# A change to a kernel

A Trainium2 kernel in raw Bass. Each change is traced through the code before it is run; then its result is given, and at the end why.

## The kernel

This version passes the check below. Parts that the changes do not touch are left out, as marked.

~~~python
from contextlib import ExitStack
import concourse.bass as bass
from concourse import mybir
ALU = mybir.AluOpType
ACT = mybir.ActivationFunctionType
F32 = mybir.dt.float32
U32 = mybir.dt.uint32
I32 = mybir.dt.int32
BF16 = mybir.dt.bfloat16
AX_X = mybir.AxisListType.X
P = 128
CONSTS = (("ident", 128), ("headmask", 6), ("vmask", 192), ("iota", 8), ("blocks_from", 5), ("earlier", 64),
          ("block", 17), ("no_token", 5), ("before", 128), ("alternate", 37))
def vit_block(nc, x, cls_tok, tok_w, tok_b, pos_emb, w_attn, b_attn, w_proj, b_proj, w_mem, b_mem, w_alpha, b_alpha,
              memory, v_w, v_b, gate_w, gate_b, w1, b1, w2, b2, out_w, out_b, bk_scale, consts, out):
    B, IMG, _, CH = x.shape
    PDIM, D = tok_w.shape
    GRID = 6
    PATCH = IMG // GRID
    NP_ = GRID * GRID
    S = NP_ + 1
    N = B * S
    N2 = N // 2
    NH, DH = 12, 16
    M = memory.shape[1]
    E, _, F = w1.shape
    H = D // 2
    HH = NH // 2
    T = -(-N // P)
    ROWS = [min(P, N - P * t) for t in range(T)]
    ROW = CH * PATCH
    IH = 2
    CK = PDIM // P
    GW = GRID
    NB = (2 * N - E) // P + E
    NW = 3
    FM = F // P
    U = B // 2
    with ExitStack() as ctx:
        def sb(name, shape, dt=F32):
            return ctx.enter_context(nc.sbuf_tensor(name, shape, dt))
        def sem(name):
            return ctx.enter_context(nc.semaphore(name))
        ps = ctx.enter_context(nc.psum_tensor("ps", [P, 8, 512], F32))
        psf = ps[:, :, :].rearrange("p a b -> p (a b)")
        at = 0
# ... lines 47 to 50 left out
        cst = sb("cst", [P, at])
        def const(name, rows=P):
            return cst[0:rows, named[name][0]:named[name][1]]
        ident = const("ident")
        headmask = const("headmask")
        vmask = const("vmask", 2 * S)
        early = sb("early", [P, 2 * PATCH * IMG * CH])
# ... lines 58 to 71 left out
        xT = sb("xT", [H + 1, 2, N])
        xr = sb("xr", [H + 1, 2, B, 2, S])
        wa = sb("wa", [H + 1, 2, 3 * D])
        q = sb("q", [H, 2, N + 64])
        mid = sb("mid", [P, 2 * HH * N])
        kd = mid[0:H, :].rearrange("p (m j n) -> p m j n", m=2, j=HH)
        xg = mid[:, 0:NB * D].rearrange("p (b n) -> p b n", b=NB)
        mf = sb("mf", [M, D])
        mT = sb("mT", [H + 1, 2, M])
        wm = sb("wm", [H + 1, 2, 2 * D])
        mkd = sb("mkd", [H, 2, HH, M])
        mvz = sb("mvz", [M, NH, 32])
        NE_ = 4
        Eb = sb("Eb", [P, NE_, 512])
# ... lines 86 to 88 left out
        NPT = 3
        PTs = sb("PTs", [P, NPT, 512])
        vbd = sb("vbd", [2 * S, 2, 2, D])
        aT = sb("aT", [H, 2, N])
        a1T = sb("a1T", [H + 1, 2, N])
        wal = sb("wal", [H + 1, 4, D])
        th = sb("th", [H, 2, N])
        fT = sb("fT", [H + 1, 2, N])
        wp = sb("wp", [H + 1, 2, D])
        gv = sb("gv", [H + 1, 2, E])
        vw = sb("vw", [H + 1, 2, 1])
# ... lines 100 to 140 left out
        R = E + 3
# ... lines 142 to 144 left out
        W1 = early[0:H + 1, 0:NW * 2 * F].rearrange("p (w a f) -> p w a f", w=NW, a=2)
        W2 = early[:, NW * 2 * F:NW * 2 * F + NW * FM * D].rearrange("p (w m n) -> p w m n", w=NW, m=FM)
        XT = sb("XT", [H + 1, 2, 2, P])
# ... lines 148 to 151 left out
        xs_dram = nc.dram_tensor("slots_in", [NB * P, D], F32).ap()
        ys_dram = nc.dram_tensor("slots_out", [NB * P, D], F32).ap()
# ... lines 154 to 162 left out
        s_set = sem("pool_setup")
        s_sel = sem("selector_ready")
# ... lines 165 to 168 left out
        s_mkc = sem("memory_keys_spread")
        s_mvc = sem("memory_values_spread")
        s_xp = sem("patch_rows_gathered")
        s_xr = sem("tokens_repeated")
# ... lines 173 to 179 left out
        s_ve = sem("variance_plus_eps")
        s_rstd = sem("rstd_ready")
# ... lines 182 to 185 left out
        s_qc = sem("queries_copied")
        s_k = sem("keys_summed")
        s_kc_a = sem("keys_spread_by_act")
        s_kc_v = sem("keys_spread_by_dve")
        s_v = sem("values_summed")
        s_vc = sem("values_masked")
# ... lines 192 to 199 left out
        s_tpc = sem("probs_transposed_copied")
        s_o = sem("heads_summed")
        s_oc = {kind: sem(f"heads_copied_{kind}") for kind in ("self", "mem")}
        s_al = sem("alpha_summed")
        s_th = sem("tanh_ready")
        s_df = sem("differences_ready")
        s_fu = sem("fused_products")
# ... lines 207 to 247 left out
        UNITS = []
# ... lines 249 to 251 left out
        NU = len(UNITS)
        PT0 = []
        k = 0
        for kind, _, _ in UNITS:
            PT0.append(k)
            k += 2 if kind == "self" else 1
        SELF = [i for i in range(NU) if UNITS[i][0] == "self"]
        assert sum(1 for kind, _, _ in UNITS if kind == "mem") == 3 * T
        S_BANK, PT_BANK, O_BANK, V_BANK = [0, 1], [2, 3, 4], {"self": 5, "mem": 6}, 7
        def unit_shape(i):
            kind, a, _ = UNITS[i]
            return (P, NH, S) if kind == "self" else (ROWS[a], 4, M)
        def unit_tile(buf, i):
            m, nh, w = unit_shape(i)
            return buf[0:m, 0:nh * w].rearrange("p (h w) -> p h w", h=nh)
        @block.sync
        def _(sp):
            xv = x.rearrange("b (g i) j c -> (b g) i (j c)", i=PATCH)
            sp.dma_start(cst[:, :], consts).then_inc(s_cst, 16)
            for ih in range(IH):
                sp.dma_start(xs[:, 8 * ih:8 * ih + 8, :], xv[:, 8 * ih:8 * ih + 8, :]).then_inc(s_x[ih], 16)
            sp.dma_start(wt[:, :, :], tok_w.rearrange("(c p) n -> p c n", p=P)).then_inc(s_wt, 16)
            def halves(dst, src, s):
                sp.dma_start(dst, src.rearrange("(a p) n -> p a n", p=H)).then_inc(s, 16)
            def row(dst, src, s):
                sp.dma_start(dst, src.rearrange("(a n) -> a n", a=1)).then_inc(s, 16)
            halves(wa[0:H, :, :], w_attn, s_wat)
            row(wa[H:H + 1, 1, :], b_attn, s_wat)
            halves(wal[0:H, :, :], w_alpha, s_wal)
            row(wal[H:H + 1, 3, :], b_alpha, s_wal)
            halves(wp[0:H, :, :], w_proj, s_wal)
            row(wp[H:H + 1, 1, :], b_proj, s_wal)
            halves(gv[0:H, :, :], gate_w, s_gw)
            row(gv[H:H + 1, 1, :], gate_b, s_gw)
            for m in range(2):
                sp.dma_start(vw[0:H, m, :], v_w.rearrange("(p a) -> p a", a=1)[H * m:H * m + H]).then_inc(s_gw, 16)
            sp.dma_start(vw[H:H + 1, 1, :], v_b).then_inc(s_gw, 16)
            sp.dma_start(ow[0:E, :], b2).then_inc(s_ow, 16)
            sp.dma_start(ow[E:E + 2, :], out_w).then_inc(s_ow, 16)
            row(ow[E + 2:E + 3, :], out_b, s_ow)
            sp.wait_ge(s_set, 9)
            sp.dma_start(bk[E:R, :], bk_scale.rearrange("(a n) -> a n", a=1).broadcast_to([3, D])).then_inc(s_ow, 16)
            def load_weights(b):
                w = b % NW
                e = nc.sync.value_load(ebi[0:1, b:b + 1], min_val=0, max_val=E - 1)
                if b >= NW:
                    sp.wait_ge(s_y, b - NW + 1)
                sp.dma_start(W1[0:H, w, :, :], w1[bass.DynSlice(e, 1)].rearrange("e (a p) f -> p (e a) f", p=H)).then_inc(s_w[w], 16)
                sp.dma_start(W1[H:H + 1, w, 1, :], b1[bass.DynSlice(e, 1)]).then_inc(s_w[w], 16)
                sp.dma_start(W2[:, w, :, :], w2[bass.DynSlice(e, 1)].rearrange("e (m p) n -> p (e m) n", p=P)).then_inc(s_w[w], 16)
            def store_outputs(b):
                sp.wait_ge(s_yc, b + 1)
                sp.dma_start(ys_dram[P * b:P * b + P, :], ysb[:, b % 3, :]).then_inc(s_yo[b % 3], 16)
            sp.wait_ge(s_eb, 1)
            for b in range(3):
                load_weights(b)
            sp.wait_ge(s_sct, 16 * 2 * T)
            for n, (b0, b1_) in enumerate(((0, 2), (2, NB))):
                sp.dma_start(xg[:, b0:b1_, :], xs_dram[P * b0:P * b1_, :].rearrange("(b p) n -> p b n", p=P)).then_inc(s_xg[n], 16)
            for b in range(3, NB):
                load_weights(b)
                store_outputs(b - 3)
            for b in range(NB - 3, NB):
                store_outputs(b)
            of = out.rearrange("b s d -> (b s) d")
            for t in range(T):
                sp.wait_ge(s_fin, 2 * (t + 1))
                sp.dma_start(of[P * t:P * t + ROWS[t], :], acc[0:ROWS[t], t, :]).then_inc(s_out, 16)
            sp.wait_ge(s_out, 16 * T)
        @block.gpsimd
        def _(pool):
            def fill(dst, value):
                pool.memset(dst, value).then_inc(s_set, 1)
# ... lines 325 to 330 left out
            fill(mv[:, :, :], 1.0)
            fill(pT[:, :, :, 0:1], 0.0)
            fill(bk[:, :], 1.0)
            pool.dma_start(mf[:, :], memory[0]).then_inc(s_mem, 16)
            pool.dma_start(wm[0:H, :, :], w_mem.rearrange("(a p) n -> p a n", p=H)).then_inc(s_mem, 16)
            pool.dma_start(wm[H:H + 1, 1, :], b_mem.rearrange("(a n) -> a n", a=1)).then_inc(s_mem, 16)
            pool.dma_start(pc[0:1, :], cls_tok[0]).then_inc(s_pos, 16)
            pool.dma_start(pc[1:S, :], pos_emb).then_inc(s_pos, 16)
            pool.dma_start(bb[1:S, :], tok_b.rearrange("(a n) -> a n", a=1).broadcast_to([NP_, D])).then_inc(s_pos, 16)
            fill(eps[:, :], 1e-5)
            fill(half[:, :], -0.5)
            fill(a1T[:, :, :], 1.0)
# ... lines 343 to 351 left out
            pool.wait_ge(s_set, 21)
            pool.dma_start(xs_dram.rearrange("(b p) n -> p b n", p=P), zero[:, None, :].broadcast_to([P, NB, D])).then_inc(s_zs, 16)
            pool.wait_ge(s_cst, 16)
            pool.tensor_copy(sel[:, :, :], ident[0:S, None, 0:S].broadcast_to([S, B, S])).then_inc(s_sel, 1)
            pool.wait_ge(s_pos, 48)
            pool.tensor_tensor(pc[:, :], pc[:, :], bb[:, :], ALU.add).then_inc(s_pc, 1)
            def rstd_of(n):
                pool.wait_ge(s_ag, T * (n + 1))
                pool.tensor_tensor(rstd[:, :], mv[:, :, 1], eps[:, :], ALU.add).then_inc(s_ve, 1)
                pool.wait_ge(s_ve, n + 1)
                pool.tensor_tensor(rstd[:, :], rstd[:, :], half[:, :], ALU.pow).then_inc(s_rstd, 1)
            rstd_of(0)
            for i in range(NU):
# ... lines 365 to 391 left out
        def _(act):
# ... lines 393 to 397 left out
            for j in range(HH):
                act.activation(mkd[:, :, j, :], ps[0:H, 7, 0:256].rearrange("p (a m) -> p a m", a=2)[:, :, 0:M], ACT.Copy,
                               scale=headmask[0:H, j:j + 1]).then_inc(s_mkc, 1)
# ... lines 401 to 409 left out
            def halves_of(dst):
                return dst.rearrange("p (a n) -> p a n", a=2)
            act.wait_ge(s_k, 1)
            for j in range(HH):
                act.activation(halves_of(kd[:, 0, j, :]), ps[0:H, 0:2, 0:N2], ACT.Copy, scale=headmask[0:H, j:j + 1]).then_inc(s_kc_a, 1)
            for m in range(2):
                act.wait_ge(s_q, m + 1)
                act.activation(halves_of(q[:, m, 0:N]), ps[0:H, 4 + 2 * m:6 + 2 * m, 0:N2], ACT.Copy).then_inc(s_qc, 1)
            def exps(i):
                act.wait_ge(s_sub, i + 1)
                e = unit_tile(Eb[:, i % NE_, :], i)
                act.activation(e, e, ACT.Exp).then_inc(s_exp, 1)
            def copy_probs(i):
                kind, a, g = UNITS[i]
                for r in range(2 if kind == "self" else 1):
                    k = PT0[i] + r
                    act.wait_ge(s_tp, k + 1)
                    if k >= NPT:
                        act.wait_ge(s_o, max(j for j in range(NU) if PT0[j] <= k - NPT) + 1)
                    if kind == "self":
                        act.activation(PTs[0:2 * S, k % NPT, 0:3 * P], ps[0:2 * S, PT_BANK[k % 3], 0:3 * P], ACT.Copy).then_inc(s_tpc, 1)
                    else:
                        m = ROWS[a]
                        act.activation(PTs[0:M, k % NPT, :].rearrange("p (c m) -> p c m", c=4)[:, :, 0:m],
                                       ps[0:M, PT_BANK[k % 3], :].rearrange("p (c m) -> p c m", c=4)[:, :, 0:m],
                                       ACT.Copy).then_inc(s_tpc, 1)
            for i in range(NU + 1):
                if i < NU:
# ... lines 438 to 447 left out
            for b in range(NB):
                act.wait_ge(s_bt, b + 1)
                act.wait_ge(s_set, 21)
                act.activation(XT[0:H, b % 2, :, :], ps[0:H, 6 + b % 2, 0:256].rearrange("p (a m) -> p a m", a=2), ACT.Copy).then_inc(s_btc, 1)
                for n in range(2):
                    if n == 0 and b >= 2:
# ... lines 454 to 458 left out
        def _(dve):
            step = {s_sv: 0, s_lgz: 0}
            def link(ins, s=s_sv):
                step[s] += 1
                ins.then_inc(s, 1)
                dve.wait_ge(s, step[s])
            dve.wait_ge(s_mkv, 2)
            dve.wait_ge(s_set, 5)
            mvv = ps[0:M, 5, 0:D].rearrange("p (j a d) -> p j a d", a=2, d=DH)
            for a in range(2):
                dve.tensor_copy(mvz[:, a::2, DH * a:DH * a + DH], mvv[:, :, a, :]).then_inc(s_mvc, 1)
# ... lines 470 to 472 left out
            dve.wait_ge(s_set, 8)
# ... lines 474 to 478 left out
            def moments(n, t):
                m = ROWS[t]
                dve.wait_ge(s_h, T * n + t + 1)
                dve.bn_stats(st6[0:m, t, :], h[0:m, t, :]).then_inc(s_st, 1)
                dve.wait_ge(s_st, T * n + t + 1)
                dve.bn_aggr(mv[0:m, t, :], st6[0:m, t, :]).then_inc(s_ag, 1)
            def normalise(n):
                dve.wait_ge(s_rstd, n + 1)
                for t in range(T):
                    m = ROWS[t]
                    if n == 1 and t == 0:
                        dve.wait_ge(s_xt, T)
                    dve.tensor_scalar(xn[0:m, t, :], h[0:m, t, :], mv[0:m, t, 0:1], rstd[0:m, t:t + 1], ALU.subtract, ALU.mult).then_inc(s_xn, 1)
                dve.wait_ge(s_xt, T * (n + 1))
                dve.tensor_copy(xT[0:H, 0, :], psf[0:H, 0:N]).then_inc(s_xtc, 1)
            dve.wait_ge(s_set, 7)
            for t in range(T):
# ... lines 496 to 501 left out
            for m in range(2):
                dve.tensor_copy(xr[:, m, :, :, :], xT[:, m, :].rearrange("p (b s) -> p b s", b=B)[:, :, None, :].broadcast_to([H + 1, B, 2, S])).then_inc(s_xr, 1)
            dve.wait_ge(s_k, 2)
            for j in range(HH):
                dve.tensor_scalar(kd[:, 1, j, :].rearrange("p (a n) -> p a n", a=2), ps[0:H, 2:4, 0:N2], headmask[0:H, j:j + 1], None, ALU.mult).then_inc(s_kc_v, 1)
            def shift(i):
                m, nh, w = unit_shape(i)
                s = unit_tile(ps[:, S_BANK[i % 2], :], i)
                dve.wait_ge(s_sc, i + 1)
                dve.tensor_reduce(mx[0:m, i % NE_, 0:nh], s, AX_X, ALU.max).then_inc(s_mx, 1)
                if i >= NE_:
                    dve.wait_ge(s_tp, PT0[i - NE_ + 1])
                dve.wait_ge(s_mx, i + 1)
                dve.tensor_tensor(unit_tile(Eb[:, i % NE_, :], i), s, mx[0:m, i % NE_, 0:nh, None].broadcast_to([m, nh, w]), ALU.subtract).then_inc(s_sub, 1)
            def sums(i):
                m, nh, w = unit_shape(i)
                dve.wait_ge(s_exp, i + 1)
                dve.tensor_reduce(sm[0:m, i % NE_, 0:nh], unit_tile(Eb[:, i % NE_, :], i), AX_X, ALU.add).then_inc(s_sum, 1)
                dve.wait_ge(s_sum, i + 1)
                dve.reciprocal(rs[0:m, i % NE_, 0:nh], sm[0:m, i % NE_, 0:nh]).then_inc(s_ri, 1)
            def mask_values(i):
                u = UNITS[i][1]
                dve.wait_ge(s_v, u + 1)
                if u >= 2:
                    dve.wait_ge(s_o, SELF[u - 2] + 1)
                dve.tensor_tensor(vbd[:, u % 2, :, :], ps[0:2 * S, V_BANK, 0:2 * D].rearrange("p (a n) -> p a n", a=2),
                                  vmask[:, None, :].broadcast_to([2 * S, 2, D]), ALU.mult).then_inc(s_vc, 1)
            def copy_heads(i):
                kind, a, g = UNITS[i]
                o = ps[0:H, O_BANK[kind], 0:256].rearrange("p (a m) -> p a m", a=2)
                if kind == "self":
                    w = 2 * S
                    dve.wait_ge(s_o, i + 1)
                    dve.tensor_copy(aT[:, :, w * a:w * a + w], o[:, :, 0:w]).then_inc(s_oc[kind], 1)
                elif g == 2:
                    m = ROWS[a]
                    dve.wait_ge(s_o, i + 1)
                    dve.tensor_copy(a1T[0:H, :, P * a:P * a + m], o[:, :, 0:m]).then_inc(s_oc[kind], 1)
            dve.wait_ge(s_set, 12)
            for i in range(NU + 3):
# ... lines 542 to 549 left out
            dve.wait_ge(s_set, 13)
            dve.wait_ge(s_oc["self"], U)
            dve.wait_ge(s_oc["mem"], T)
            dve.wait_ge(s_al, 2)
            dve.tensor_tensor(fT[0:H, :, :], aT[:, :, :], a1T[0:H, :, :], ALU.add).then_inc(s_df, 1)
            dve.tensor_tensor(aT[:, :, :], aT[:, :, :], a1T[0:H, :, :], ALU.subtract).then_inc(s_df, 1)
            dve.wait_ge(s_df, 2)
            for a in range(2):
                n = slice(a * N2, (a + 1) * N2)
                dve.wait_ge(s_th, a + 1)
                dve.scalar_tensor_tensor(out=th[:, :, n], in0=th[:, :, n], scalar=0.5, in1=aT[:, :, n], op0=ALU.mult, op1=ALU.mult).then_inc(s_fu, 1)
                dve.wait_ge(s_fu, a + 1)
                dve.scalar_tensor_tensor(out=fT[0:H, :, n], in0=fT[0:H, :, n], scalar=0.5, in1=th[:, :, n], op0=ALU.mult, op1=ALU.add).then_inc(s_ft, 1)
            for t in range(T):
                m = ROWS[t]
# ... lines 565 to 568 left out
            dve.wait_ge(s_vr, 1)
            dve.tensor_scalar(vrow[:, :].rearrange("p (a n) -> p a n", a=2), ps[0:1, 4:6, 0:N2], -3.0, 3.0, ALU.max, ALU.min).then_inc(s_vrc, 1)
            dve.wait_ge(s_vrc, 1)
            dve.tensor_copy(vrev[:, :].rearrange("p (b s) -> p b s", b=B), vrow[:, :].rearrange("p (b s) -> p b s", b=B)[:, :, ::-1]).then_inc(s_vrc, 1)
            dve.wait_ge(s_set, 16)
# ... lines 574 to 586 left out
            dve.tensor_copy(trib[:, :], const("before")).then_inc(s_lgz, 1)
            for k in range(2):
                dve.tensor_tensor(oh[:, k, :, :], i8f[:, :, k:k + 1].broadcast_to([P, T, E]), io, ALU.is_equal).then_inc(s_lgz, 1)
            dve.wait_ge(s_lgz, 4)
            dve.wait_ge(s_set, 20)
            dve.tensor_tensor(ohs[:, 0:T, :], oh[:, 0, :, :], oh[:, 1, :, :], ALU.add).then_inc(s_lgz, 1)
            dve.wait_ge(s_rt, 1)
            rank = ps[:, 7, 0:(T + 1) * E].rearrange("p (t e) -> p t e", e=E)
            steps = [5]
            def route(ins):
                steps[0] += 1
                ins.then_inc(s_lgz, 1)
                dve.wait_ge(s_lgz, steps[0])
            route(dve.tensor_tensor(cmp5[:, :, :], rank[:, T, :, None].broadcast_to([P, E, T]), const("blocks_from")[:, None, :].broadcast_to([P, E, T]), ALU.is_gt))
            route(dve.tensor_reduce(nblk[:, :], cmp5[:, :, :], AX_X, ALU.add))
            route(dve.tensor_tensor(cmp8[:, :, :], nblk[:, None, :].broadcast_to([P, E, E]), const("earlier").rearrange("p (a e) -> p a e", a=E), ALU.mult))
# ... lines 603 to 620 left out
            def copy_block(b):
                dve.wait_ge(s_y, b + 1)
                if b >= 3:
                    dve.wait_ge(s_yo[b % 3], 16 * (b // 3))
                dve.tensor_copy(ysb[:, b % 3, :], ps[:, 4 + b % 2, 0:D]).then_inc(s_yc, 1)
            dve.wait_ge(s_ct, 1)
            dve.wait_ge(s_set, 18)
# ... lines 628 to 669 left out
        def _(pe):
# ... lines 671 to 676 left out
            for m in range(2):
                o = ps[0:H, 7, 128 * m:128 * m + M]
                pe.matmul(o, wm[0:H, 0, H * m:H * m + H], mT[0:H, 0, :], start=True, stop=False)
                ins = pe.matmul(o, wm[:, 1, H * m:H * m + H], mT[:, 1, :], start=False, stop=True)
            ins.then_inc(s_mkv, 1)
            pe.matmul(ps[0:M, 5, 0:D], mT[0:H, 0, :], wm[0:H, 0, D:2 * D], start=True, stop=False)
            pe.matmul(ps[0:M, 5, 0:D], mT[:, 1, :], wm[:, 1, D:2 * D], start=False, stop=True).then_inc(s_mkv, 1)
            for n in range(2 * CK):
                c, g = n // 2, n % 2
# ... lines 686 to 713 left out
            def to_features(n):
                for t in range(T):
                    m = ROWS[t]
                    pe.wait_ge(s_xn, T * n + t + 1)
                    pe.transpose(psf[0:H, P * t:P * t + m], xn[0:m, t, 0:H], ident[0:m, 0:m])
                    pe.transpose(psf[0:H, 1024 + P * t:1024 + P * t + m], xn[0:m, t, H:D], ident[0:m, 0:m]).then_inc(s_xt, 1)
# ... lines 720 to 722 left out
            def project(col, b0):
                for a in range(2):
                    n = slice(a * N2, (a + 1) * N2)
                    o = ps[0:H, b0 + a, 0:N2]
                    pe.matmul(o, wa[0:H, 0, col:col + H], xT[0:H, 0, n], start=True, stop=False)
                    ins = pe.matmul(o, wa[:, 1, col:col + H], xT[:, 1, n], start=False, stop=True)
                return ins
# ... lines 730 to 754 left out
            def values(i):
                u = UNITS[i][1]
                if u >= 1:
                    pe.wait_ge(s_vc, u)
                for r in range(2):
                    o = ps[0:2 * S, V_BANK, D * r:D * (r + 1)]
                    pe.matmul(o, xr[0:H, 0, 2 * u + r, :, :], wa[0:H, 0, 2 * D:3 * D], start=True, stop=False)
                    ins = pe.matmul(o, xr[:, 1, 2 * u + r, :, :], wa[:, 1, 2 * D:3 * D], start=False, stop=True)
                ins.then_inc(s_v, 1)
            def transposes(i):
                kind, a, g = UNITS[i]
                e = Eb[:, i % NE_, :]
                pe.wait_ge(s_pr, i + 1)
                for r in range(2 if kind == "self" else 1):
                    k = PT0[i] + r
                    if k >= 3:
                        pe.wait_ge(s_tpc, k - 2)
                    o = ps[:, PT_BANK[k % 3], :]
                    if kind == "self":
                        for c in range(3):
                            h0 = 2 * (3 * r + c) * S
                            ins = pe.transpose(o[0:2 * S, P * c:P * c + P], e[:, h0:h0 + 2 * S], ident)
                    else:
                        m = ROWS[a]
                        for c in range(4):
                            ins = pe.transpose(o[0:M, P * c:P * c + m], e[0:m, c * M:(c + 1) * M], ident[0:m, 0:m])
                    ins.then_inc(s_tp, 1)
            def heads(i):
                kind, a, g = UNITS[i]
                o = ps[:, O_BANK[kind], :]
                if a and not g:
                    pe.wait_ge(s_oc[kind], a)
                if kind == "self":
                    pe.wait_ge(s_tpc, PT0[i] + 2)
                    pe.wait_ge(s_vc, a + 1)
                    for c in range(6):
                        pt = PTs[0:2 * S, (PT0[i] + c // 3) % NPT, P * (c % 3):P * (c % 3) + P]
                        for r in range(2):
                            c0_ = (c // 3) * P + r * S
                            ins = pe.matmul(o[32 * (c % 3):32 * (c % 3) + 32, c0_:c0_ + S], vbd[:, a % 2, r, 32 * c:32 * c + 32],
                                            pt[:, 64 * r:64 * r + S], start=True, stop=True)
                else:
                    pe.wait_ge(s_tpc, PT0[i] + 1)
                    m = ROWS[a]
                    pt = PTs[0:M, PT0[i] % NPT, :]
                    for c in range(4):
                        j = 2 * g + c // 2
                        ins = pe.matmul(o[32 * (j % 3):32 * (j % 3) + 32, (j // 3) * P:(j // 3) * P + m], mvz[:, 4 * g + c, :],
                                        pt[:, P * c:P * c + m], start=(c % 2 == 0), stop=(c % 2 == 1))
                ins.then_inc(s_o, 1)
# ... lines 805 to 816 left out
            for a in range(2):
                n = slice(a * N2, (a + 1) * N2)
                for m in range(2):
                    o = ps[0:H, 2 * a + m, 0:N2]
                    c = slice(H * m, H * m + H)
                    pe.matmul(o, wal[0:H, 0, c], aT[:, 0, n], start=True, stop=False)
                    pe.matmul(o, wal[0:H, 1, c], aT[:, 1, n], start=False, stop=False)
                    pe.matmul(o, wal[0:H, 2, c], a1T[0:H, 0, n], start=False, stop=False)
                    ins = pe.matmul(o, wal[:, 3, c], a1T[:, 1, n], start=False, stop=True)
                ins.then_inc(s_al, 1)
            for t in range(T):
# ... lines 828 to 833 left out
                pe.matmul(o, fT[0:H, 0, n], wp[0:H, 0, :], start=True, stop=False)
                pe.matmul(o, fT[:, 1, n], wp[:, 1, :], start=False, stop=True).then_inc(s_pj, 1)
            to_features(1)
            pe.wait_ge(s_gw, 80)
            pe.wait_ge(s_xtc, 4)
            for t in range(T):
                m = ROWS[t]
                n = slice(P * t, P * t + m)
                pe.matmul(ps[0:m, 6, 8 * t:8 * t + 8], xT[0:H, 0, n], gv[0:H, 0, :], start=True, stop=False)
                ins = pe.matmul(ps[0:m, 6, 8 * t:8 * t + 8], xT[:, 1, n], gv[:, 1, :], start=False, stop=True)
            ins.then_inc(s_gt, 1)
            for a in range(2):
                n = slice(a * N2, (a + 1) * N2)
                pe.matmul(ps[0:1, 4 + a, 0:N2], vw[0:H, 0, :], xT[0:H, 0, n], start=True, stop=False)
# ... lines 848 to 861 left out
            def spread(b):
                pe.wait_ge(s_xg[0 if b < 2 else 1], 16)
                if b >= 2:
                    pe.wait_ge(s_btc, b - 1)
                for m in range(2):
                    ins = pe.transpose(ps[0:H, 6 + b % 2, P * m:P * m + P], xg[:, b, H * m:H * m + H], ident)
                ins.then_inc(s_bt, 1)
            def hidden(b):
                w = b % NW
                pe.wait_ge(s_w[w], 48 * (b // NW + 1))
                pe.wait_ge(s_btc, b + 1)
                if b >= 2:
                    pe.wait_ge(s_ge, 2 * b - 2)
                for f in range(FM):
                    o = ps[:, 2 * (b % 2) + f // 3, P * (f % 3):P * (f % 3) + P]
                    pe.matmul(o, W1[0:H, w, 0, P * f:P * f + P], XT[0:H, b % 2, 0, :], start=True, stop=False)
                    ins = pe.matmul(o, W1[:, w, 1, P * f:P * f + P], XT[:, b % 2, 1, :], start=False, stop=True)
                    if f % 3 == 2:
                        ins.then_inc(s_h1, 1)
            def outputs(b):
                w = b % NW
                if b >= 2:
                    pe.wait_ge(s_yc, b - 1)
                o = ps[:, 4 + b % 2, 0:D]
                for f in range(FM):
                    if f % 3 == 0:
                        pe.wait_ge(s_ge, 2 * b + f // 3 + 1)
                    ins = pe.matmul(o, hT[:, b % 2, f, :], W2[:, w, f, :], start=(f == 0), stop=(f == FM - 1))
                ins.then_inc(s_y, 1)
# ... lines 891 to 908 left out
_INS = ["x", "cls_tok", "L0_tok_W", "L0_tok_b", "L0_tok_pos_emb", "L0_attn_w_attn", "L0_attn_b_attn", "L0_attn_w_proj",
# ... lines 910 to 912 left out
def kernel(**inputs):
# ... lines 914 to 919 left out
    for name in _INS:
# ... lines 921 to 924 left out
        args.append(nc.dram_tensor(f"in_{name}", a.shape, _mybir.dt.from_np(a.dtype), kind="ExternalInput").ap())
# ... lines 926 to 941 left out
    args.append(nc.dram_tensor("in_consts", consts.shape, _mybir.dt.float32, kind="ExternalInput").ap())
    args.append(nc.dram_tensor("out_0", (16, 37, 192), _mybir.dt.float32, kind="ExternalOutput").ap())
# ... lines 944 to 947 left out
~~~

## The check

Each version is built for the chip and then run in the instruction-level simulator with its race detector on. The run must end, and the outputs must be finite and agree with the reference within bounds. A version can fail by a data race, a semaphore race, a deadlock, NaN or inf, wrong values, a read of memory that it has not written, or a refusal by the build. The simulator fills memory that was never written with NaN and refuses most reads of bytes that still belong to an earlier tile.

## Change 1, to the kernel above

~~~diff
--- before.py
+++ after.py
@@ -53,7 +53,7 @@
             return cst[0:rows, named[name][0]:named[name][1]]
         ident = const("ident")
         headmask = const("headmask")
-        vmask = const("vmask", 2 * S)
+        vmask = const("vmask")
         early = sb("early", [P, 2 * PATCH * IMG * CH])
         xs = early[0:B * GRID, 0:PATCH * IMG * CH].rearrange("p (i j) -> p i j", i=PATCH)
         xp = early[0:B * GRID, PATCH * IMG * CH:].rearrange("p (g i j) -> p g i j", g=GW, i=PATCH)
@@ -69,18 +69,30 @@
         eps = sb("eps", [P, T])
         half = sb("half", [P, T])
         rstd = sb("rstd", [P, T])
-        xT = sb("xT", [H + 1, 2, N])
-        xr = sb("xr", [H + 1, 2, B, 2, S])
-        wa = sb("wa", [H + 1, 2, 3 * D])
-        q = sb("q", [H, 2, N + 64])
+        xT = sb("xT", [P, 2, N])
+        XR = B * 2 * S
+        xrf = sb("xr", [P, 2 * XR + P])
+        xr = xrf[:, 0:2 * XR].rearrange("p (m b r s) -> p m b r s", m=2, b=B, r=2)
+        wsb = sb("wsb", [P, 16 * D + 2 * E + 2])
+        wcol = [0]
+        def weights(halves, n):
+            c = wcol[0]
+            wcol[0] += halves * n
+            return wsb[:, c:c + halves * n].rearrange("p (a n) -> p a n", a=halves)
+        wm = weights(2, 2 * D)
+        wa = weights(2, 3 * D)
+        wal = weights(4, D)
+        wp = weights(2, D)
+        gv = weights(2, E)
+        vw = weights(2, 1)
+        q = sb("q", [P, 2, N + 64])
         mid = sb("mid", [P, 2 * HH * N])
-        kd = mid[0:H, :].rearrange("p (m j n) -> p m j n", m=2, j=HH)
+        kd = mid[:, :].rearrange("p (m j n) -> p m j n", m=2, j=HH)
         xg = mid[:, 0:NB * D].rearrange("p (b n) -> p b n", b=NB)
         mf = sb("mf", [M, D])
-        mT = sb("mT", [H + 1, 2, M])
-        wm = sb("wm", [H + 1, 2, 2 * D])
-        mkd = sb("mkd", [H, 2, HH, M])
-        mvz = sb("mvz", [M, NH, 32])
+        mT = sb("mT", [P, 2, M])
+        mkd = sb("mkd", [P, 2, HH, M])
+        mvz = sb("mvz", [P, NH, 32])
         NE_ = 4
         Eb = sb("Eb", [P, NE_, 512])
         mx = sb("mx", [P, NE_, NH])
@@ -88,15 +100,11 @@
         rs = sb("rs", [P, NE_, NH])
         NPT = 3
         PTs = sb("PTs", [P, NPT, 512])
-        vbd = sb("vbd", [2 * S, 2, 2, D])
-        aT = sb("aT", [H, 2, N])
-        a1T = sb("a1T", [H + 1, 2, N])
-        wal = sb("wal", [H + 1, 4, D])
+        vbd = sb("vbd", [P, 2, 2, D])
+        aT = sb("aT", [P, 2, N])
+        a1T = sb("a1T", [P, 2, N])
         th = sb("th", [H, 2, N])
-        fT = sb("fT", [H + 1, 2, N])
-        wp = sb("wp", [H + 1, 2, D])
-        gv = sb("gv", [H + 1, 2, E])
-        vw = sb("vw", [H + 1, 2, 1])
+        fT = sb("fT", [P, 2, N])
         lg = sb("lg", [P, T, E])
         m8 = sb("m8", [P, T, 8])
         i8 = sb("i8", [P, T, 8], U32)
@@ -142,9 +150,9 @@
         feats = sb("feats", [R, N])
         ow = sb("ow", [R, D])
         bk = sb("bk", [R, D])
-        W1 = early[0:H + 1, 0:NW * 2 * F].rearrange("p (w a f) -> p w a f", w=NW, a=2)
+        W1 = early[:, 0:NW * 2 * F].rearrange("p (w a f) -> p w a f", w=NW, a=2)
         W2 = early[:, NW * 2 * F:NW * 2 * F + NW * FM * D].rearrange("p (w m n) -> p w m n", w=NW, m=FM)
-        XT = sb("XT", [H + 1, 2, 2, P])
+        XT = sb("XT", [P, 2, 2, P])
         hT = sb("hT", [P, 2, FM, P])
         ysb = sb("ysb", [P, 3, D])
         acc = sb("acc", [P, T, D])
@@ -161,6 +169,8 @@
         s_gw = sem("gate_weights_landed")
         s_ow = sem("spec_weights_landed")
         s_set = sem("pool_setup")
+        s_wz = sem("weight_rows_cleared")
+        s_w1z = sem("expert_weight_rows_cleared")
         s_sel = sem("selector_ready")
         s_pc = sem("positions_ready")
         s_mt = sem("memory_transposed")
@@ -276,6 +286,7 @@
             def row(dst, src, s):
                 sp.dma_start(dst, src.rearrange("(a n) -> a n", a=1)).then_inc(s, 16)
             halves(wa[0:H, :, :], w_attn, s_wat)
+            sp.wait_ge(s_wz, 1)
             row(wa[H:H + 1, 1, :], b_attn, s_wat)
             halves(wal[0:H, :, :], w_alpha, s_wal)
             row(wal[H:H + 1, 3, :], b_alpha, s_wal)
@@ -289,7 +300,7 @@
             sp.dma_start(ow[0:E, :], b2).then_inc(s_ow, 16)
             sp.dma_start(ow[E:E + 2, :], out_w).then_inc(s_ow, 16)
             row(ow[E + 2:E + 3, :], out_b, s_ow)
-            sp.wait_ge(s_set, 9)
+            sp.wait_ge(s_set, 11)
             sp.dma_start(bk[E:R, :], bk_scale.rearrange("(a n) -> a n", a=1).broadcast_to([3, D])).then_inc(s_ow, 16)
             def load_weights(b):
                 w = b % NW
@@ -303,6 +314,7 @@
                 sp.wait_ge(s_yc, b + 1)
                 sp.dma_start(ys_dram[P * b:P * b + P, :], ysb[:, b % 3, :]).then_inc(s_yo[b % 3], 16)
             sp.wait_ge(s_eb, 1)
+            sp.wait_ge(s_w1z, 1)
             for b in range(3):
                 load_weights(b)
             sp.wait_ge(s_sct, 16 * 2 * T)
@@ -328,17 +340,21 @@
             fill(mT[:, :, :], 1.0)
             fill(mvz[:, :, :], 0.0)
             fill(q[:, :, N:N + 64], 0.0)
+            fill(xrf[:, 2 * XR:2 * XR + P], 0.0)
+            fill(Eb[:, :, 4 * M:], 0.0)
             fill(mv[:, :, :], 1.0)
             fill(pT[:, :, :, 0:1], 0.0)
             fill(bk[:, :], 1.0)
             pool.dma_start(mf[:, :], memory[0]).then_inc(s_mem, 16)
             pool.dma_start(wm[0:H, :, :], w_mem.rearrange("(a p) n -> p a n", p=H)).then_inc(s_mem, 16)
+            pool.wait_ge(s_wz, 1)
             pool.dma_start(wm[H:H + 1, 1, :], b_mem.rearrange("(a n) -> a n", a=1)).then_inc(s_mem, 16)
             pool.dma_start(pc[0:1, :], cls_tok[0]).then_inc(s_pos, 16)
             pool.dma_start(pc[1:S, :], pos_emb).then_inc(s_pos, 16)
             pool.dma_start(bb[1:S, :], tok_b.rearrange("(a n) -> a n", a=1).broadcast_to([NP_, D])).then_inc(s_pos, 16)
             fill(eps[:, :], 1e-5)
             fill(half[:, :], -0.5)
+            fill(aT[:, :, :], 1.0)
             fill(a1T[:, :, :], 1.0)
             fill(fT[:, :, :], 1.0)
             fill(lg[:, :, :], 0.0)
@@ -349,7 +365,7 @@
             fill(oneb[:, :], 1.0)
             fill(ohs[:, :, :], 0.0)
             fill(XT[:, :, :, :], 1.0)
-            pool.wait_ge(s_set, 21)
+            pool.wait_ge(s_set, 24)
             pool.dma_start(xs_dram.rearrange("(b p) n -> p b n", p=P), zero[:, None, :].broadcast_to([P, NB, D])).then_inc(s_zs, 16)
             pool.wait_ge(s_cst, 16)
             pool.tensor_copy(sel[:, :, :], ident[0:S, None, 0:S].broadcast_to([S, B, S])).then_inc(s_sel, 1)
@@ -361,6 +377,9 @@
                 pool.wait_ge(s_ve, n + 1)
                 pool.tensor_tensor(rstd[:, :], rstd[:, :], half[:, :], ALU.pow).then_inc(s_rstd, 1)
             rstd_of(0)
+            pool.wait_ge(s_rstd, 1)
+            pool.memset(W1[H:P, :, :, :], 0.0).then_inc(s_w1z, 1)
+            pool.wait_ge(s_w1z, 1)
             for i in range(NU):
                 m, nh, w = unit_shape(i)
                 pool.wait_ge(s_ri, i + 1)
@@ -396,8 +415,8 @@
             act.wait_ge(s_mkv, 1)
             act.wait_ge(s_cst, 16)
             for j in range(HH):
-                act.activation(mkd[:, :, j, :], ps[0:H, 7, 0:256].rearrange("p (a m) -> p a m", a=2)[:, :, 0:M], ACT.Copy,
-                               scale=headmask[0:H, j:j + 1]).then_inc(s_mkc, 1)
+                act.activation(mkd[:, :, j, :], ps[:, 7, 0:256].rearrange("p (a m) -> p a m", a=2)[:, :, 0:M], ACT.Copy,
+                               scale=headmask[:, j:j + 1]).then_inc(s_mkc, 1)
             for n in range(1, 2 * CK, 2):
                 act.wait_ge(s_pt, n + 1)
                 c, g = n // 2, n % 2
@@ -411,10 +430,10 @@
                 return dst.rearrange("p (a n) -> p a n", a=2)
             act.wait_ge(s_k, 1)
             for j in range(HH):
-                act.activation(halves_of(kd[:, 0, j, :]), ps[0:H, 0:2, 0:N2], ACT.Copy, scale=headmask[0:H, j:j + 1]).then_inc(s_kc_a, 1)
+                act.activation(halves_of(kd[:, 0, j, :]), ps[:, 0:2, 0:N2], ACT.Copy, scale=headmask[:, j:j + 1]).then_inc(s_kc_a, 1)
             for m in range(2):
                 act.wait_ge(s_q, m + 1)
-                act.activation(halves_of(q[:, m, 0:N]), ps[0:H, 4 + 2 * m:6 + 2 * m, 0:N2], ACT.Copy).then_inc(s_qc, 1)
+                act.activation(halves_of(q[:, m, 0:N]), ps[:, 4 + 2 * m:6 + 2 * m, 0:N2], ACT.Copy).then_inc(s_qc, 1)
             def exps(i):
                 act.wait_ge(s_sub, i + 1)
                 e = unit_tile(Eb[:, i % NE_, :], i)
@@ -427,11 +446,11 @@
                     if k >= NPT:
                         act.wait_ge(s_o, max(j for j in range(NU) if PT0[j] <= k - NPT) + 1)
                     if kind == "self":
-                        act.activation(PTs[0:2 * S, k % NPT, 0:3 * P], ps[0:2 * S, PT_BANK[k % 3], 0:3 * P], ACT.Copy).then_inc(s_tpc, 1)
+                        act.activation(PTs[:, k % NPT, 0:3 * P], ps[:, PT_BANK[k % 3], 0:3 * P], ACT.Copy).then_inc(s_tpc, 1)
                     else:
                         m = ROWS[a]
-                        act.activation(PTs[0:M, k % NPT, :].rearrange("p (c m) -> p c m", c=4)[:, :, 0:m],
-                                       ps[0:M, PT_BANK[k % 3], :].rearrange("p (c m) -> p c m", c=4)[:, :, 0:m],
+                        act.activation(PTs[:, k % NPT, :].rearrange("p (c m) -> p c m", c=4)[:, :, 0:m],
+                                       ps[:, PT_BANK[k % 3], :].rearrange("p (c m) -> p c m", c=4)[:, :, 0:m],
                                        ACT.Copy).then_inc(s_tpc, 1)
             for i in range(NU + 1):
                 if i < NU:
@@ -447,7 +466,7 @@
             act.activation(g2[:, :], g1[:, :], ACT.Exp).then_inc(s_g2, 1)
             for b in range(NB):
                 act.wait_ge(s_bt, b + 1)
-                act.wait_ge(s_set, 21)
+                act.wait_ge(s_set, 24)
                 act.activation(XT[0:H, b % 2, :, :], ps[0:H, 6 + b % 2, 0:256].rearrange("p (a m) -> p a m", a=2), ACT.Copy).then_inc(s_btc, 1)
                 for n in range(2):
                     if n == 0 and b >= 2:
@@ -457,6 +476,7 @@
                                    ACT.Gelu_apprx_tanh).then_inc(s_ge, 1)
         @block.vector
         def _(dve):
+            dve.memset(wsb[H:P, :], 0.0).then_inc(s_wz, 1)
             step = {s_sv: 0, s_lgz: 0}
             def link(ins, s=s_sv):
                 step[s] += 1
@@ -466,11 +486,11 @@
             dve.wait_ge(s_set, 5)
             mvv = ps[0:M, 5, 0:D].rearrange("p (j a d) -> p j a d", a=2, d=DH)
             for a in range(2):
-                dve.tensor_copy(mvz[:, a::2, DH * a:DH * a + DH], mvv[:, :, a, :]).then_inc(s_mvc, 1)
+                dve.tensor_copy(mvz[0:M, a::2, DH * a:DH * a + DH], mvv[:, :, a, :]).then_inc(s_mvc, 1)
             for ih in range(IH):
                 dve.wait_ge(s_x[ih], 16)
                 dve.tensor_copy(xp[:, :, 8 * ih:8 * ih + 8, :], xs[:, 8 * ih:8 * ih + 8, :].rearrange("p i (g j) -> p g i j", g=GW)).then_inc(s_xp, 1)
-            dve.wait_ge(s_set, 8)
+            dve.wait_ge(s_set, 10)
             for n in range(0, 2 * CK, 2):
                 dve.wait_ge(s_pt, n + 1)
                 c, g = n // 2, n % 2
@@ -491,7 +511,7 @@
                     dve.tensor_scalar(xn[0:m, t, :], h[0:m, t, :], mv[0:m, t, 0:1], rstd[0:m, t:t + 1], ALU.subtract, ALU.mult).then_inc(s_xn, 1)
                 dve.wait_ge(s_xt, T * (n + 1))
                 dve.tensor_copy(xT[0:H, 0, :], psf[0:H, 0:N]).then_inc(s_xtc, 1)
-            dve.wait_ge(s_set, 7)
+            dve.wait_ge(s_set, 9)
             for t in range(T):
                 m = ROWS[t]
                 dve.wait_ge(s_tok, t + 1)
@@ -500,10 +520,10 @@
             normalise(0)
             dve.wait_ge(s_xtc, 2)
             for m in range(2):
-                dve.tensor_copy(xr[:, m, :, :, :], xT[:, m, :].rearrange("p (b s) -> p b s", b=B)[:, :, None, :].broadcast_to([H + 1, B, 2, S])).then_inc(s_xr, 1)
+                dve.tensor_copy(xr[:, m, :, :, :], xT[:, m, :].rearrange("p (b s) -> p b s", b=B)[:, :, None, :].broadcast_to([P, B, 2, S])).then_inc(s_xr, 1)
             dve.wait_ge(s_k, 2)
             for j in range(HH):
-                dve.tensor_scalar(kd[:, 1, j, :].rearrange("p (a n) -> p a n", a=2), ps[0:H, 2:4, 0:N2], headmask[0:H, j:j + 1], None, ALU.mult).then_inc(s_kc_v, 1)
+                dve.tensor_scalar(kd[:, 1, j, :].rearrange("p (a n) -> p a n", a=2), ps[:, 2:4, 0:N2], headmask[:, j:j + 1], None, ALU.mult).then_inc(s_kc_v, 1)
             def shift(i):
                 m, nh, w = unit_shape(i)
                 s = unit_tile(ps[:, S_BANK[i % 2], :], i)
@@ -524,20 +544,20 @@
                 dve.wait_ge(s_v, u + 1)
                 if u >= 2:
                     dve.wait_ge(s_o, SELF[u - 2] + 1)
-                dve.tensor_tensor(vbd[:, u % 2, :, :], ps[0:2 * S, V_BANK, 0:2 * D].rearrange("p (a n) -> p a n", a=2),
-                                  vmask[:, None, :].broadcast_to([2 * S, 2, D]), ALU.mult).then_inc(s_vc, 1)
+                dve.tensor_tensor(vbd[:, u % 2, :, :], ps[:, V_BANK, 0:2 * D].rearrange("p (a n) -> p a n", a=2),
+                                  vmask[:, None, :].broadcast_to([P, 2, D]), ALU.mult).then_inc(s_vc, 1)
             def copy_heads(i):
                 kind, a, g = UNITS[i]
                 o = ps[0:H, O_BANK[kind], 0:256].rearrange("p (a m) -> p a m", a=2)
                 if kind == "self":
                     w = 2 * S
                     dve.wait_ge(s_o, i + 1)
-                    dve.tensor_copy(aT[:, :, w * a:w * a + w], o[:, :, 0:w]).then_inc(s_oc[kind], 1)
+                    dve.tensor_copy(aT[0:H, :, w * a:w * a + w], o[:, :, 0:w]).then_inc(s_oc[kind], 1)
                 elif g == 2:
                     m = ROWS[a]
                     dve.wait_ge(s_o, i + 1)
                     dve.tensor_copy(a1T[0:H, :, P * a:P * a + m], o[:, :, 0:m]).then_inc(s_oc[kind], 1)
-            dve.wait_ge(s_set, 12)
+            dve.wait_ge(s_set, 15)
             for i in range(NU + 3):
                 if i < NU:
                     shift(i)
@@ -547,17 +567,17 @@
                     sums(i - 1)
                 if i >= 3:
                     copy_heads(i - 3)
-            dve.wait_ge(s_set, 13)
+            dve.wait_ge(s_set, 16)
             dve.wait_ge(s_oc["self"], U)
             dve.wait_ge(s_oc["mem"], T)
             dve.wait_ge(s_al, 2)
-            dve.tensor_tensor(fT[0:H, :, :], aT[:, :, :], a1T[0:H, :, :], ALU.add).then_inc(s_df, 1)
-            dve.tensor_tensor(aT[:, :, :], aT[:, :, :], a1T[0:H, :, :], ALU.subtract).then_inc(s_df, 1)
+            dve.tensor_tensor(fT[0:H, :, :], aT[0:H, :, :], a1T[0:H, :, :], ALU.add).then_inc(s_df, 1)
+            dve.tensor_tensor(aT[0:H, :, :], aT[0:H, :, :], a1T[0:H, :, :], ALU.subtract).then_inc(s_df, 1)
             dve.wait_ge(s_df, 2)
             for a in range(2):
                 n = slice(a * N2, (a + 1) * N2)
                 dve.wait_ge(s_th, a + 1)
-                dve.scalar_tensor_tensor(out=th[:, :, n], in0=th[:, :, n], scalar=0.5, in1=aT[:, :, n], op0=ALU.mult, op1=ALU.mult).then_inc(s_fu, 1)
+                dve.scalar_tensor_tensor(out=th[:, :, n], in0=th[:, :, n], scalar=0.5, in1=aT[0:H, :, n], op0=ALU.mult, op1=ALU.mult).then_inc(s_fu, 1)
                 dve.wait_ge(s_fu, a + 1)
                 dve.scalar_tensor_tensor(out=fT[0:H, :, n], in0=fT[0:H, :, n], scalar=0.5, in1=th[:, :, n], op0=ALU.mult, op1=ALU.add).then_inc(s_ft, 1)
             for t in range(T):
@@ -570,7 +590,7 @@
             dve.tensor_scalar(vrow[:, :].rearrange("p (a n) -> p a n", a=2), ps[0:1, 4:6, 0:N2], -3.0, 3.0, ALU.max, ALU.min).then_inc(s_vrc, 1)
             dve.wait_ge(s_vrc, 1)
             dve.tensor_copy(vrev[:, :].rearrange("p (b s) -> p b s", b=B), vrow[:, :].rearrange("p (b s) -> p b s", b=B)[:, :, ::-1]).then_inc(s_vrc, 1)
-            dve.wait_ge(s_set, 16)
+            dve.wait_ge(s_set, 19)
             dve.wait_ge(s_gt, 1)
             for t in range(T):
                 m = ROWS[t]
@@ -588,7 +608,7 @@
             for k in range(2):
                 dve.tensor_tensor(oh[:, k, :, :], i8f[:, :, k:k + 1].broadcast_to([P, T, E]), io, ALU.is_equal).then_inc(s_lgz, 1)
             dve.wait_ge(s_lgz, 4)
-            dve.wait_ge(s_set, 20)
+            dve.wait_ge(s_set, 23)
             dve.tensor_tensor(ohs[:, 0:T, :], oh[:, 0, :, :], oh[:, 1, :, :], ALU.add).then_inc(s_lgz, 1)
             dve.wait_ge(s_rt, 1)
             rank = ps[:, 7, 0:(T + 1) * E].rearrange("p (t e) -> p t e", e=E)
@@ -624,7 +644,7 @@
                     dve.wait_ge(s_yo[b % 3], 16 * (b // 3))
                 dve.tensor_copy(ysb[:, b % 3, :], ps[:, 4 + b % 2, 0:D]).then_inc(s_yc, 1)
             dve.wait_ge(s_ct, 1)
-            dve.wait_ge(s_set, 18)
+            dve.wait_ge(s_set, 21)
             dve.tensor_copy(feats[0:E, :], psf[0:E, 6 * 512:6 * 512 + N]).then_inc(s_ctc, 1)
             dve.wait_ge(s_ar, 32)
             link(dve.tensor_scalar(ar[:, :], ar[:, :], -2.0, None, ALU.add))
@@ -675,11 +695,11 @@
             ins.then_inc(s_mt, 1)
             pe.wait_ge(s_mtc, 1)
             for m in range(2):
-                o = ps[0:H, 7, 128 * m:128 * m + M]
-                pe.matmul(o, wm[0:H, 0, H * m:H * m + H], mT[0:H, 0, :], start=True, stop=False)
-                ins = pe.matmul(o, wm[:, 1, H * m:H * m + H], mT[:, 1, :], start=False, stop=True)
+                o = ps[:, 7, 128 * m:128 * m + M]
+                pe.matmul(o, wm[:, 0, H * m:H * m + P], mT[:, 0, :], start=True, stop=False)
+                ins = pe.matmul(o, wm[:, 1, H * m:H * m + P], mT[:, 1, :], start=False, stop=True)
             ins.then_inc(s_mkv, 1)
-            pe.matmul(ps[0:M, 5, 0:D], mT[0:H, 0, :], wm[0:H, 0, D:2 * D], start=True, stop=False)
+            pe.matmul(ps[0:M, 5, 0:D], mT[:, 0, :], wm[:, 0, D:2 * D], start=True, stop=False)
             pe.matmul(ps[0:M, 5, 0:D], mT[:, 1, :], wm[:, 1, D:2 * D], start=False, stop=True).then_inc(s_mkv, 1)
             for n in range(2 * CK):
                 c, g = n // 2, n % 2
@@ -723,9 +743,9 @@
             def project(col, b0):
                 for a in range(2):
                     n = slice(a * N2, (a + 1) * N2)
-                    o = ps[0:H, b0 + a, 0:N2]
-                    pe.matmul(o, wa[0:H, 0, col:col + H], xT[0:H, 0, n], start=True, stop=False)
-                    ins = pe.matmul(o, wa[:, 1, col:col + H], xT[:, 1, n], start=False, stop=True)
+                    o = ps[:, b0 + a, 0:N2]
+                    pe.matmul(o, wa[:, 0, col:col + P], xT[:, 0, n], start=True, stop=False)
+                    ins = pe.matmul(o, wa[:, 1, col:col + P], xT[:, 1, n], start=False, stop=True)
                 return ins
             project(D, 0).then_inc(s_k, 1)
             project(D + H, 2).then_inc(s_k, 1)
@@ -757,9 +777,10 @@
                 if u >= 1:
                     pe.wait_ge(s_vc, u)
                 for r in range(2):
-                    o = ps[0:2 * S, V_BANK, D * r:D * (r + 1)]
-                    pe.matmul(o, xr[0:H, 0, 2 * u + r, :, :], wa[0:H, 0, 2 * D:3 * D], start=True, stop=False)
-                    ins = pe.matmul(o, xr[:, 1, 2 * u + r, :, :], wa[:, 1, 2 * D:3 * D], start=False, stop=True)
+                    o = ps[:, V_BANK, D * r:D * (r + 1)]
+                    c = (2 * u + r) * 2 * S
+                    pe.matmul(o, xrf[:, c:c + P], wa[:, 0, 2 * D:3 * D], start=True, stop=False)
+                    ins = pe.matmul(o, xrf[:, XR + c:XR + c + P], wa[:, 1, 2 * D:3 * D], start=False, stop=True)
                 ins.then_inc(s_v, 1)
             def transposes(i):
                 kind, a, g = UNITS[i]
@@ -773,11 +794,11 @@
                     if kind == "self":
                         for c in range(3):
                             h0 = 2 * (3 * r + c) * S
-                            ins = pe.transpose(o[0:2 * S, P * c:P * c + P], e[:, h0:h0 + 2 * S], ident)
+                            ins = pe.transpose(o[:, P * c:P * c + P], e[:, h0:h0 + P], ident)
                     else:
                         m = ROWS[a]
                         for c in range(4):
-                            ins = pe.transpose(o[0:M, P * c:P * c + m], e[0:m, c * M:(c + 1) * M], ident[0:m, 0:m])
+                            ins = pe.transpose(o[:, P * c:P * c + m], e[0:m, c * M:c * M + P], ident[0:m, 0:m])
                     ins.then_inc(s_tp, 1)
             def heads(i):
                 kind, a, g = UNITS[i]
@@ -788,7 +809,7 @@
                     pe.wait_ge(s_tpc, PT0[i] + 2)
                     pe.wait_ge(s_vc, a + 1)
                     for c in range(6):
-                        pt = PTs[0:2 * S, (PT0[i] + c // 3) % NPT, P * (c % 3):P * (c % 3) + P]
+                        pt = PTs[:, (PT0[i] + c // 3) % NPT, P * (c % 3):P * (c % 3) + P]
                         for r in range(2):
                             c0_ = (c // 3) * P + r * S
                             ins = pe.matmul(o[32 * (c % 3):32 * (c % 3) + 32, c0_:c0_ + S], vbd[:, a % 2, r, 32 * c:32 * c + 32],
@@ -796,7 +817,7 @@
                 else:
                     pe.wait_ge(s_tpc, PT0[i] + 1)
                     m = ROWS[a]
-                    pt = PTs[0:M, PT0[i] % NPT, :]
+                    pt = PTs[:, PT0[i] % NPT, :]
                     for c in range(4):
                         j = 2 * g + c // 2
                         ins = pe.matmul(o[32 * (j % 3):32 * (j % 3) + 32, (j // 3) * P:(j // 3) * P + m], mvz[:, 4 * g + c, :],
@@ -819,9 +840,9 @@
                 for m in range(2):
                     o = ps[0:H, 2 * a + m, 0:N2]
                     c = slice(H * m, H * m + H)
-                    pe.matmul(o, wal[0:H, 0, c], aT[:, 0, n], start=True, stop=False)
-                    pe.matmul(o, wal[0:H, 1, c], aT[:, 1, n], start=False, stop=False)
-                    pe.matmul(o, wal[0:H, 2, c], a1T[0:H, 0, n], start=False, stop=False)
+                    pe.matmul(o, wal[:, 0, c], aT[:, 0, n], start=True, stop=False)
+                    pe.matmul(o, wal[:, 1, c], aT[:, 1, n], start=False, stop=False)
+                    pe.matmul(o, wal[:, 2, c], a1T[:, 0, n], start=False, stop=False)
                     ins = pe.matmul(o, wal[:, 3, c], a1T[:, 1, n], start=False, stop=True)
                 ins.then_inc(s_al, 1)
             for t in range(T):
@@ -831,7 +852,7 @@
                 if t >= 4:
                     pe.wait_ge(s_h, T + t - 3)
                 o = ps[0:m, 4 + t % 4, 0:D]
-                pe.matmul(o, fT[0:H, 0, n], wp[0:H, 0, :], start=True, stop=False)
+                pe.matmul(o, fT[:, 0, n], wp[:, 0, :], start=True, stop=False)
                 pe.matmul(o, fT[:, 1, n], wp[:, 1, :], start=False, stop=True).then_inc(s_pj, 1)
             to_features(1)
             pe.wait_ge(s_gw, 80)
@@ -839,12 +860,12 @@
             for t in range(T):
                 m = ROWS[t]
                 n = slice(P * t, P * t + m)
-                pe.matmul(ps[0:m, 6, 8 * t:8 * t + 8], xT[0:H, 0, n], gv[0:H, 0, :], start=True, stop=False)
+                pe.matmul(ps[0:m, 6, 8 * t:8 * t + 8], xT[:, 0, n], gv[:, 0, :], start=True, stop=False)
                 ins = pe.matmul(ps[0:m, 6, 8 * t:8 * t + 8], xT[:, 1, n], gv[:, 1, :], start=False, stop=True)
             ins.then_inc(s_gt, 1)
             for a in range(2):
                 n = slice(a * N2, (a + 1) * N2)
-                pe.matmul(ps[0:1, 4 + a, 0:N2], vw[0:H, 0, :], xT[0:H, 0, n], start=True, stop=False)
+                pe.matmul(ps[0:1, 4 + a, 0:N2], vw[:, 0, :], xT[:, 0, n], start=True, stop=False)
                 ins = pe.matmul(ps[0:1, 4 + a, 0:N2], vw[:, 1, :], xT[:, 1, n], start=False, stop=True)
             ins.then_inc(s_vr, 1)
             pe.wait_ge(s_lgz, 5)
@@ -874,7 +895,7 @@
                     pe.wait_ge(s_ge, 2 * b - 2)
                 for f in range(FM):
                     o = ps[:, 2 * (b % 2) + f // 3, P * (f % 3):P * (f % 3) + P]
-                    pe.matmul(o, W1[0:H, w, 0, P * f:P * f + P], XT[0:H, b % 2, 0, :], start=True, stop=False)
+                    pe.matmul(o, W1[:, w, 0, P * f:P * f + P], XT[:, b % 2, 0, :], start=True, stop=False)
                     ins = pe.matmul(o, W1[:, w, 1, P * f:P * f + P], XT[:, b % 2, 1, :], start=False, stop=True)
                     if f % 3 == 2:
                         ins.then_inc(s_h1, 1)
~~~

### Trace

**1. The diff in order.**
- vmask is widened from 2·S rows to all 128.
- `xT`, `q`, `mT`, `mkd`, `mvz`, `vbd`, `aT`, `a1T`, `fT`, `XT` and the views `kd`, `W1` go to P partitions.
- `xr` becomes a view of `xrf` with P spare columns. Six weight tiles become views of `wsb`.
- New semaphores: `s_wz` and `s_w1z`.
- SP: waits `s_wz` before the first bias row and `s_w1z` before the experts; 9 becomes 11.
- Pool: three new fills (`xrf` tail, `Eb[:, :, 4*M:]`, `aT`), a wait on `s_wz`, 21 becomes 24, a memset of `W1[H:P]`.
- ACT: the copies into `mkd`, `kd`, `q`, `PTs` read 128 partitions; 21 becomes 24.
- DVE: a memset of `wsb[H:P]` comes first; renumbered `s_set` waits; widened `xr`, `kd`, `vbd`; narrowed `mvz`, `aT`.
- PE: K=128 operands, and 128-wide stationary slices in memory keys, `project`, `values` and `transposes`.

Numbers: GRID=6 gives S=37. The output shape (16, 37, 192) gives B=16, D=192, N=592, H=96, T=5, last ROWS=80, XR=16·2·37=1184.

**2. Does `wsb` hold its views?** wm takes 4D, wa 6D, wal 4D, wp 2D, which is 16D; gv takes 2E and vw 2. The sum equals the declared width. SBUF is charged per partition, so raising H+1 to P adds no bytes, and six tiles merged keep their sum. The one real addition is the 128-column tail, 512 bytes.

**3. Bias rows against the memset.** `dve.memset(wsb[H:P, :], 0.0).then_inc(s_wz, 1)` writes rows 96..127, bias row 96 included. SP issues `row(wa[H:H + 1, 1, :], ...)` after `sp.wait_ge(s_wz, 1)`, and all later bias rows and the `vw` row follow on SP. Pool waits before its `b_mem` DMA. The unguarded `halves` loads touch rows 0..95 only. Can this wait hang? The memset is the first DVE instruction and waits on nothing, so it cannot.
For PE, the weight semaphores include bias transfers issued after the memset. `s_gw` at 80 counts five DMAs (two gv, three vw). The full count means all data landed, as the Trainium skill says on DMA semaphores, so the zeros are ordered too. The first waits for `s_mem`, `s_wat` and `s_wal` are left out.

**4. The `s_set` renumbering.** Old waits place mvz at 5, q at 6, mv at 7, pT at 8, bk at 9. The new `xrf` and `Eb` fills become 7 and 8, so mv is 9, pT 10, bk 11, which match the edits. Then eps 12, half 13, aT 14, a1T 15, fT 16, lg 17. DVE's 12→15 and 13→16 match a1T and fT. The later ones shift by three: 16→19, 18→21, 20→23, 21→24. DVE's wait of 5 for mvz stays right. Every printed wait agrees; waits on left-out lines cannot be judged.

**5. Rows 96..127 of the contractions.** Half 0 formerly used 96 rows; now it adds 32 products. For `mT`, the fill writes 1.0 everywhere and the weight rows are 0 in half 0. In half 1, row 96 is the bias and 97..127 are 0. The same holds for wal (aT and a1T rows 1.0; only half 3 has a bias), wp with fT, and gv and vw with xT. `aT` is filled at 14, DVE waits 15 before `copy_heads`, and PE reaches aT after that chain.
Are the xT rows 97..127 written? Its fill is in left-out lines and is not in the diff. The printed code writes `xT[0:H, 0, :]` only, so this stays unseen.

**6. Wider stationary slices.** wm: m=1 takes columns 96..223 of 384. wa: `project(D + H, 2)` takes 288..415 of 576. All are loaded weights, so the output rows 96..127 are finite features of other columns. `kd` and `mkd` multiply them by `headmask[:, j:j + 1]`. If those mask rows are zero, the extra q rows contribute nothing. `cst` is loaded whole by `cst[:, :]`, so the rows are written; their values are built in left-out lines. Six heads-pairs of 16 rows cover exactly 96, and zero above is the natural filling, but it is not printed. The full-partition PSUM reads match: ps[:, 0:8] are written on 128 rows by `project`, and bank 7 by the memory keys.

**7. `values`.** For u=0, r=0: c=0, columns 0..127. Middle u=4, r=1: c=666, up to 793. Last u=7, r=1: c=1110, half 0 reads to 1237, past 1184 into half 1, which is written. Half 1 reads to 2421 of 2496; beyond 2367 is the zero tail. The tail fill is number 7; DVE passed `s_set` 10 before the `xr` copies, so the order reaches whoever waits on `s_xr`. Could half 0 of the last sample meet an unfinished half 1? DVE writes both before the second `s_xr`, and half 1's own read needs that too. PE's wait line is left out. Output rows 74..127 are finite and `vmask` masks them, again if its lower rows are zero.

**8. `transposes`.** Self: h0 is 0, 74, ..., 370; the last slice ends at 498 of 512, while the unit writes 0..443. Columns from 4M on are cleared by the Eb fill, so 444..497 are written where 4M ≤ 444; the value of M is not printed, and M ≤ 128 from the layout. Memory: c=3 reads 3M..3M+127, inside 512 for M ≤ 128. Beyond 4M it sees zeros or older finite values. DVE waits `s_set` 15 before the first shift, so the fill precedes it. Does a reused slot get overwritten early? `dve.wait_ge(s_tp, PT0[i - NE_ + 1])` waits for the old unit's transposes, wide reads included.
Outputs are 128 partitions by 128 or m columns, so ACT's full-row copies read only written PSUM. In `heads` both operands have 128 rows; rows past 74 meet masked `vbd`, rows past M meet mvz zeros.

**9. Experts.** W1 lies in `early`, where xs and xp occupy rows 0..B·GRID=96. The memset covers rows 96..127, which those views do not touch. SP's `sp.wait_ge(s_w1z, 1)` precedes `load_weights`, so the b1 row lands later. Reloads write rows 0..96 only and leave zeros in place. XT rows 96..127 keep 1.0; ACT writes `XT[0:H]` after `s_set` 24. Pool's wait on `s_rstd` 1 is met by its own earlier instruction, so no cycle arises.

**10. PSUM quadrants.** The widened writes add the fourth quadrant in banks that the same instructions already used, with the same reader counts: `s_vc` guards bank 7, `s_tpc` k−2 guards the PT banks. `scores` reads kd after the copies; its waits are left out.

**11. Weighing.** No printed line yields a fault. The riskiest new access is the read of Eb columns past the unit's own tile, closed by `fill(Eb[:, :, 4*M:], 0.0)` under `dve.wait_ge(s_set, 15)`. What remains is the mask constants' lower rows, the xT fill's extent, the value of M and the waits on left-out lines, all unprinted. The version is expected to pass.

Verdict before the run: it passes the check (chance of passing: 83 in 100).

### Result

The version passed the check.

## Why change 1 passed

A near version failed with a data race:

~~~text
RaceCondition: Serialization hazard (Pool instruction with Q7 core 6 writing SBUF partitions 96-111 then Pool instruction with Q7 core 0 writing SBUF partitions 96-111): the earlier instruction is Pool instruction #40 and engine Pool is only synchronized with Pool instructions through #39 when the current instruction issues; two Q7 cores both reading, or both writing, the same 16 SBUF partitions at the same time can corrupt data and hang the Pool engine (seen on trn2 hardware). Make the Pool engine wait for the earlier instruction's completion before it issues the current one.
Earlier instruction:
[cut]
~~~

From that version to this one:

~~~diff
--- before.py
+++ after.py
@@ -378,5 +378,7 @@
                 pool.tensor_tensor(rstd[:, :], rstd[:, :], half[:, :], ALU.pow).then_inc(s_rstd, 1)
             rstd_of(0)
+            pool.wait_ge(s_rstd, 1)
             pool.memset(W1[H:P, :, :, :], 0.0).then_inc(s_w1z, 1)
+            pool.wait_ge(s_w1z, 1)
             for i in range(NU):
                 m, nh, w = unit_shape(i)
~~~

The place most easily broken is the new Pool instruction `pool.memset(W1[H:P, :, :, :], 0.0)`. Its operand starts at partition 96 and covers 32 rows, while the `rstd` `ALU.pow` instruction before it works from partition 0; after it comes the loop over `NU` units, whose Pool instructions are among the left-out lines. The message states the rule: two Q7 cores that both read, or both write, the same 16 partitions at once can corrupt data and hang the Pool engine. Cores are counted from the operand's start partition, so core 0 of the memset writes partitions 96-111, and core 6 of an instruction starting at 0 writes the same ones. The GPSIMD page of the Trainium skill adds that consecutive Pool instructions are no barrier between cores.

The version that passes puts `pool.wait_ge(s_rstd, 1)` before the memset and `pool.wait_ge(s_w1z, 1)` after it. The near version differs by exactly these two lines. Its message has core 6 first and core 0 second, which fits `ALU.pow` followed by the memset; that pair is likely, since instruction #40 is not named. The first wait closes it. The second closes the mirror case, memset and then the loop's instructions; no run shows that one alone.

On a chip. No chip run of this version is shown, and a pass in the simulator leaves that open.

The trace in hindsight. The forecast was right, but the trace did not reach the risk that the near version shows. Step 9 read `pool.wait_ge(s_rstd, 1)` only for deadlock ("no cycle arises") and never mentioned `pool.wait_ge(s_w1z, 1)`; the Q7 overlap on partitions 96-111 was not examined. Step 11 named the Eb columns as riskiest.

Step 9 is false in "xs and xp occupy rows 0..B·GRID=96": 16·6=96 rows are 0..95.

Steps 5, 6, 7, 8 and 10 rested on what the print does not show: the xT fill, the mask constants, PE's waits, the value of M. The pass settles, for the check, that those bytes were written and ordered and the values agreed.

To carry over. When a Pool instruction starting at a partition other than 0 is added, map its Q7 cores from that start and check that Pool has a wait for completion or an explicit drain between it and each other Pool instruction in which a different core also reads, or also writes, the same 16 partitions.
